# Causal attention, then two layers of windowed attention and gated feed-forward

A Trainium2 kernel in raw Bass, and a series of changes to it. Each change is traced through the code, then its result is given.

Five engines each run their own instruction stream, ordered by semaphores and by a barrier on `phase` between parts of the kernel. The local-attention part loops over `DEPTH` layers and `BATCH` batches in pairs of heads: `pe` forms products and transposes in PSUM banks, `act` copies high halves out and takes exponentials, `dve` subtracts to get low halves, and `pool` normalises queries and keys in `turn_qk`. The work is pipelined, so each layer runs a prologue on `first = (l, 0)` and the batch loop then continues from slot `AHEAD`. A `Signal` turns a batch and an index into an absolute semaphore value: `per` is the number of raises per batch, `over` the extra raises of a layer's prologue, and `credit` an amount added once at the start and also in `at`.

## The inputs

The reference program's inputs, by name, type and shape:

~~~text
L0_attn_x: float32 [8, 512, 128]
L0_attn_w_q: float32 [16, 64, 128]
L0_attn_w_k: float32 [16, 64, 128]
L0_attn_w_v: float32 [16, 64, 128]
L0_attn_w_o: float32 [1024, 128]
L0_ffn_wqkv: float32 [2, 128, 1536]
L0_ffn_q_scale: float32 [2, 64]
L0_ffn_k_scale: float32 [2, 64]
L0_ffn_wo: float32 [2, 512, 128]
L0_ffn_ln_g: float32 [2, 128]
L0_ffn_ln_b: float32 [2, 128]
L0_ffn_w1: float32 [2, 128, 682]
L0_ffn_b1: float32 [2, 682]
L0_ffn_w2: float32 [2, 341, 128]
L0_ffn_b2: float32 [2, 128]
~~~

## The kernel

This version passes the check below. Parts that the changes do not touch are left out, as marked.

~~~python
from contextlib import ExitStack
import numpy as np
import concourse.bass as bass
from concourse import mybir
F32 = mybir.dt.float32
F32R = mybir.dt.float32r
F16 = mybir.dt.float16
BF16 = mybir.dt.bfloat16
ALU = mybir.AluOpType
ACT = mybir.ActivationFunctionType
AX = mybir.AxisListType
P = 128
BATCH, T, C = 8, 512, 128
NT = T // P
H, DK = 16, 64
PAIRS = H // 2
DEPTH = 2
LH, LD = 8, 64
LPAIRS = LH // 2
INNER = LH * LD
WINDOW = 64
HID = int(C * 4 * 2 / 3)
HC = [(0, 128), (128, 128), (256, HID - 256)]
EPS = 1e-5
MASKED = -1e30
SW = [P * (j + 1) for j in range(NT)]
SO = [sum(SW[:j]) for j in range(NT)]
SCORES = sum(SW)
TG = [[(0, 0), (0, 1), (1, 1), (0, 2)], [(1, 2), (2, 2), (0, 3), (1, 3)], [(2, 3), (3, 3)]]
TG_NEEDS = [max(j for _, j in blks) for blks in TG]
TO = {blk: 512 * g + P * n for g, blks in enumerate(TG) for n, blk in enumerate(blks)}
POOL_STEPS = 5
AHEAD = 3
class Signal:
    def __init__(self, nc, ctx, name, per, credit=0, over=0):
        self.sem, self.per, self.credit, self.over = ctx.enter_context(nc.semaphore(name)), per, credit, over
    def at(self, it, n):
        if isinstance(it, tuple):
            l, b = it
            return l * (BATCH * self.per + self.over) + b * self.per + (n + self.credit)
        return it * self.per + (n + self.credit)
class Steps:
    def __init__(self, eng, raised):
        self.eng, self.raised, self.n, self.it = eng, raised, 0, 0
    def start(self, it):
        self.it, self.n = it, 0
    def did(self, ins):
        ins.then_inc(self.raised.sem, 1)
        self.n += 1
    def settle(self):
        self.eng.wait_ge(self.raised.sem, self.raised.at(self.it, self.n))
    def end(self):
        assert self.n == self.raised.per, (self.n, self.raised.per)
def sandwich(nc, x, w_q, w_k, w_v, w_o, wqkv, q_scale, k_scale, wo, ln_g, ln_b, w1, b1, w2, b2,
             ident_c, causal_c, band_c, rope_cos_c, rope_sin_c, out):
    ctx = ExitStack()
    with ctx:
        def sb(name, shape, dt=F32):
            return ctx.enter_context(nc.sbuf_tensor(name, shape, dt))
        def sem(name):
            return ctx.enter_context(nc.semaphore(name))
        def sig(name, per, credit=0, over=0):
            return Signal(nc, ctx, name, per, credit, over)
        bank = [ctx.enter_context(nc.psum_tensor(f"bank{i}", [P, 512], F32)) for i in range(6)]
        wide = ctx.enter_context(nc.psum_tensor("wide", [P, 1024], F32))
# ... lines 66 to 123 left out
        osb = ysb[:, :, :, :, :].rearrange("p a j e n -> p a (j e n)")
        ot = [mid[n][:, :].rearrange("p (c t) -> p c t", c=LPAIRS) for n in range(2)]
        hs = sb("hs", [P, NT, C])
        gel = prob[:, 0, 0:1024].rearrange("p (a n) -> p a n", a=2)
# ... lines 128 to 138 left out
        v_ps, v_hi, v_lo = sig("v_ps", 8), sig("v_hi", 8), sig("v_lo", 8)
        z_ps, z_hi, z_lo = sig("z_ps", H), sig("z_hi", H), sig("z_lo", H)
        s_ps, s_max, s_exp = sig("scores_ps", H * NT), sig("scores_max", H * NT), sig("probs_ready", H * NT, H * NT)
        pt_ps, pt_hi, pt_lo = sig("pt_ps", 3 * H), sig("pt_hi", 3 * H), sig("pt_lo", 3 * H, 3 * H)
        y_ps, y_norm = sig("y_ps", PAIRS), sig("y_norm", PAIRS, PAIRS)
        yt_ps, yt_hi, yt_lo = sig("yt_ps", PAIRS), sig("yt_hi", PAIRS), sig("yt_lo", PAIRS)
        a_ps, a_sb, a_back = sig("a_ps", 1), sig("a_sb", 1), sig("a_back", 1)
        r_step = sig("r_step", 2 * NT, over=7)
        o_step = sig("o_step", NT)
        p_step = sig("p_step", POOL_STEPS * NT, POOL_STEPS, over=3 * POOL_STEPS)
        bxs, bxt_ps = sig("bxs", 16, over=16), sig("bxt_ps", 1, over=1)
        bh_hi, bh_lo = sig("bh_hi", 2, over=2), sig("bh_lo", 2, over=2)
        bqk_ps, bv_ps, bsq = sig("bqk_ps", NT, over=4), sig("bv_ps", NT, over=3), sig("bsq", NT, over=4)
        bssq = sig("bssq", NT, 1, over=3)
        brot, bqk = sig("brot", NT, over=3), sig("bqk", NT, over=3)
        bqt_ps, bqt_hi = sig("bqt_ps", NT, over=2), sig("bqt_hi", 3 * NT, over=6)
        bqt_lo = sig("bqt_lo", 3 * NT, over=6)
        bv_hi, bv_lo = sig("bv_hi", 4 * NT, over=12), sig("bv_lo", 4 * NT, 4, over=12)
        bs_ps, bmax, bexp = sig("bs_ps", 16, over=4), sig("bmax", 16, over=4), sig("bexp", 32, 4, over=8)
        bpt_ps, bpt_hi, bpt_lo = sig("bpt_ps", 16, over=3), sig("bpt_hi", 16, over=3), sig("bpt_lo", 16, 2, over=3)
        by_ps, by_norm = sig("by_ps", NT), sig("by_norm", NT, NT)
        bot_ps, bot_hi, bot_lo = sig("bot_ps", NT), sig("bot_hi", NT), sig("bot_lo", NT)
        bo_ps, bo_sb, bo_back, bx = sig("bo_ps", 1), sig("bo_sb", 1), sig("bo_back", 1), sig("bx", 1, 1)
        c_step = sig("c_step", NT * 2)
        chs, chs_dma, chn = sig("chs", 1), sig("chs_dma", 32), sig("chn", NT, NT)
        ct_ps, ct_hi, ct_lo = sig("ct_ps", 1), sig("ct_hi", 1), sig("ct_lo", 1)
        cg_ps, ca_ps, cgel, cu = sig("cg_ps", 3), sig("ca_ps", 3), sig("cgel", 3), sig("cu", 3, 3)
        cu_hi, cu_lo = sig("cu_hi", 3), sig("cu_lo", 3)
        co_ps, co_sb, co_back, cx = sig("co_ps", 1), sig("co_sb", 1), sig("co_back", 1), sig("cx", 1, 1)
# ... lines 168 to 172 left out
        def hold(eng, semaphore, value):
            eng.wait_ge(semaphore, value)
            eng.sem_inc(held, 1)
        def barrier(eng, n):
            eng.drain().then_inc(phase, 1)
            hold(eng, phase, n * 5)
# ... lines 179 to 194 left out
        def inverse_root(pool, root, it, k):
            pool.wait_ge(root[0].sem, root[0].at(it, k + 1))
            pool.tensor_tensor(rstd[:, :], vare[:, :], mhalf[:, 0:NT], ALU.pow).then_inc(root[1].sem, 1)
        def three(pe, acc, left, right, start=True, stop=True):
            pe.matmul(acc, left[0], right[0], start=start, stop=False)
            pe.matmul(acc, left[0], right[1], start=False, stop=False)
            return pe.matmul(acc, left[1], right[0], start=False, stop=stop)
        def cut(pair, f):
            return [f(t) for t in pair]
        block = ctx.enter_context(nc.Block())
# ... lines 205 to 228 left out
                def layer(w, pattern="o a b -> (o a) b", **kw):
                    return w[bass.ds(l, 1)].rearrange(pattern, **kw)
# ... lines 231 to 265 left out
        def _(pool):
# ... lines 267 to 278 left out
            with pool.Fori(0, DEPTH) as l:
# ... lines 280 to 289 left out
                def turn_qk(it, j):
                    steps = Steps(pool, p_step)
                    steps.start(it)
                    steps.n = POOL_STEPS * j
                    pool.wait_ge(bsq.sem, bsq.at(it, j + 1))
                    squares = sq.rearrange("p (h d) -> p h d", d=LD)
                    for w in (LD // 2, LD // 4):
                        steps.did(pool.tensor_tensor(squares[:, :, 0:w], squares[:, :, 0:w], squares[:, :, w:2 * w], ALU.add))
                        if w == LD // 2:
                            steps.settle()
                    pool.wait_ge(brot.sem, brot.at(it, j + 1))
                    steps.did(pool.tensor_tensor(qk[j % 2][:, :], rot_a[:, :], rot_b[:, :], ALU.add))
                    hold(pool, bssq.sem, bssq.at(it, j + 1))
                    steps.did(pool.tensor_scalar(ssqc[:, :], ssq[:, :], 1e-24, None, ALU.max))
                    steps.settle()
                    steps.did(pool.tensor_tensor(rnorm[:, :], ssqc[:, :], mhalf[:, :], ALU.pow))
                    steps.settle()
                    assert steps.n == POOL_STEPS * (j + 1)
                    v = qk[j % 2][:, :].rearrange("p (h d) -> p h d", d=LD)
                    pool.tensor_tensor(v, v, rnorm[:, :, None].to_broadcast([P, 2 * LH, LD]),
                                       ALU.mult).then_inc(bqk.sem, 1)
                for j in range(3):
                    turn_qk((l, 0), j)
                with pool.Fori(0, BATCH) as b:
                    for j in range(3, 3 + NT):
                        turn_qk((l, b), j)
                barrier(pool, l * 3 + 4)
                with pool.Fori(0, BATCH) as b:
                    it = l * BATCH + b
                    pool.wait_ge(chn.sem, chn.at(it, 0))
                    pool.tensor_copy(hs[:, :, 0:C // 2], xf[:, bass.ds(b * NT, NT), 0:C // 2]).then_inc(chs.sem, 1)
                    inverse_root(pool, c_root, it, 0)
                    for n in range(3):
                        rows = HC[n][1]
# ... lines 324 to 330 left out
        def _(act):
            def copy(dst, src):
                return act.activation(dst, src, ACT.Copy)
# ... lines 334 to 347 left out
            def a_exp(b, h, j):
                n = h * NT + j
                act.wait_ge(s_max.sem, s_max.at(b, n + 1))
                act.activation(prob[:, h % 2, SO[j]:SO[j] + SW[j]], bank[n % 3][:, 0:SW[j]], ACT.Exp,
                               bias=negmax[:, h % 2, j:j + 1],
                               accum_out=rsum[:, h // 2 % 2, h % 2, j:j + 1]).then_inc(s_exp.sem, 1)
            def a_pt(b, h, g):
                n = 3 * h + g
                w = P * len(TG[g])
                act.wait_ge(pt_ps.sem, pt_ps.at(b, n + 1))
                copy(pt[0][:, h % 2, 512 * g:512 * g + w], bank[3 + n % 2][:, 0:w]).then_inc(pt_hi.sem, 1)
            def a_z(b, h):
                act.wait_ge(z_ps.sem, z_ps.at(b, h + 1))
                copy(zt[0][:, h % 2, :], bank[5][:, :]).then_inc(z_hi.sem, 1)
            def a_yt(b, p):
                act.wait_ge(yt_ps.sem, yt_ps.at(b, p + 1))
                copy(yt[0][:, :], bank[5][:, :]).then_inc(yt_hi.sem, 1)
            def a_xt(b):
                act.wait_ge(xt_ps.sem, xt_ps.at(b, 1))
                copy(xt[0][:, :], bank[5][:, :]).then_inc(xt_hi.sem, 1)
            def a_v(b, groups):
                for g in groups:
                    act.wait_ge(v_ps.sem, v_ps.at(b, g + 1))
                    copy(vv[0][:, g // 2, 512 * (g % 2):512 * (g % 2) + 512], bank[g % 3][:, :]).then_inc(v_hi.sem, 1)
# ... lines 372 to 402 left out
            def b_exp(it, j, p):
                q = j * LPAIRS + p
                act.wait_ge(bmax.sem, bmax.at(it, q + 1))
                m0 = 1 if j % NT == 0 else 0
                w = LD * (3 - m0)
                for e in range(2):
                    act.activation(lprob[:, q % 2, m0:3, e, :],
                                   bank[q % 2][:, e * w:(e + 1) * w].rearrange("p (m n) -> p m n", n=LD), ACT.Exp,
                                   bias=lneg[:, q % 4, e:e + 1],
                                   accum_out=lsum[:, j % 2, 2 * p + e:2 * p + e + 1]).then_inc(bexp.sem, 1)
            def b_pt(it, j, p):
                q = j * LPAIRS + p
                m0 = 1 if j % NT == 0 else 0
                act.wait_ge(bpt_ps.sem, bpt_ps.at(it, q + 1))
                copy(lpt[0][:, q % 2, m0:3, :].rearrange("p m n -> p (m n)"),
                     bank[2 + 2 * (q % 2)][:, m0 * P:3 * P]).then_inc(bpt_hi.sem, 1)
            def b_sq(it, j):
                act.wait_ge(bqk_ps.sem, bqk_ps.at(it, j + 1))
                act.wait_ge(bssq.sem, bssq.at(it, j))
                act.activation(sq[:, :], wide[:, :], ACT.Square).then_inc(bsq.sem, 1)
            def b_v(it, j):
                act.wait_ge(bv_ps.sem, bv_ps.at(it, j + 1))
                vp = bank[5][:, :].rearrange("p (c e n) -> p c e n", c=LPAIRS, e=2)
                for r in range(2):
                    for e in range(2):
                        copy(vb[0][DK * e:DK * e + DK, 2 * (j % NT) + r, :, DK * e:DK * e + DK],
                             vp[DK * r:DK * r + DK, :, e, :]).then_inc(bv_hi.sem, 1)
            def b_qt(it, j):
                act.wait_ge(bqt_ps.sem, bqt_ps.at(it, j + 1))
                copy(qt[0][:, j % 2, :, :].rearrange("p c n -> p (c n)"), wide[:, 0:512]).then_inc(bqt_hi.sem, 1)
                for e in range(2):
                    copy(kt[0][DK * e:DK * e + DK, :, e, P * (j % NT):P * (j % NT) + P],
                         wide[DK * e:DK * e + DK, 512:1024].rearrange("p (c n) -> p c n", c=LPAIRS)).then_inc(bqt_hi.sem, 1)
            def b_ot(it, j):
                act.wait_ge(bot_ps.sem, bot_ps.at(it, j + 1))
                copy(ot[0][:, :, P * j:P * j + P], bank[5][:, :].rearrange("p (c n) -> p c n", c=LPAIRS)).then_inc(bot_hi.sem, 1)
            act.sem_inc(bexp.sem, bexp.credit)
            with act.Fori(0, DEPTH) as l:
                act.wait_ge(s_lw, (l + 1) * 16 * 21)
                copy(wl[0][:, :], raw_qkv).then_inc(lay_act, 1)
                copy(wol[0][:, :, :], raw_wo).then_inc(lay_act, 1)
                copy(w2l[0][:, 0:2, :], raw_w2[:, 0:2, :]).then_inc(lay_act, 1)
                copy(w2l[0][0:HC[2][1], 2, :], raw_w2[0:HC[2][1], 2, :]).then_inc(lay_act, 1)
                act.wait_ge(lay_dve, l * 16 + 1)
                copy(w1l[0][:, :], w1g[:, :]).then_inc(lay_act, 1)
                barrier(act, l * 3 + 3)
                def b_xt(it, b):
                    act.wait_ge(bxt_ps.sem, bxt_ps.at(it, b + 1))
                    copy(xt[0][0:DK, :], bank[5][0:DK, :]).then_inc(bh_hi.sem, 1)
                    copy(xt[0][DK:P, 1:T], bank[5][DK:P, 0:T - 1]).then_inc(bh_hi.sem, 1)
                first = (l, 0)
                def slot(it, j, p):
                    b_pt(it, j, p)
                    b_exp(it, *divmod(j * LPAIRS + p + 1, LPAIRS))
                    if p == 0:
                        b_v(it, j + 2)
                    if p == 1:
                        b_qt(it, j + 1)
                        if j == 1:
                            b_xt(it, 1)
                    if p == 2:
                        if j == NT:
                            b_ot(it, NT - 1)
                        b_sq(it, j + 3)
                    if p == 3:
                        if j:
                            b_ot(it, j - 1)
                b_xt(first, 0)
                b_sq(first, 0)
                b_v(first, 0)
                b_sq(first, 1)
                b_v(first, 1)
                b_qt(first, 0)
                b_sq(first, 2)
                b_exp(first, 0, 0)
                for n in range(AHEAD):
                    slot(first, *divmod(n, LPAIRS))
                with act.Fori(0, BATCH) as b:
                    it = (l, b)
                    for n in range(AHEAD, AHEAD + NT * LPAIRS):
                        slot(it, *divmod(n, LPAIRS))
                    act.wait_ge(bo_ps.sem, bo_ps.at(it, 1))
                    copy(tail[:, :], bank[5][:, :]).then_inc(bo_sb.sem, 1)
                barrier(act, l * 3 + 4)
# ... lines 487 to 490 left out
                    def c_uhi(n):
                        rows = HC[n][1]
                        act.wait_ge(cu.sem, cu.at(it, n + 1))
                        copy(ut[0][0:rows, n, :], ugl[0:rows, n % 2, :]).then_inc(cu_hi.sem, 1)
# ... lines 495 to 506 left out
        def _(dve):
# ... lines 508 to 521 left out
            barrier(dve, 1)
            def low(dst, full, high):
                return dve.tensor_tensor(dst, full, high.bitcast(F32) if high.dtype == F32R else high, ALU.subtract)
            def a_max(b, h, j):
                n = h * NT + j
                dve.wait_ge(s_ps.sem, s_ps.at(b, n + 1))
                dve.tensor_reduce(negmax[:, h % 2, j:j + 1], bank[n % 3][:, 0:SW[j]], AX.X, ALU.max,
                                  negate=True).then_inc(s_max.sem, 1)
            def a_pt(b, h, g):
                n = 3 * h + g
                w = P * len(TG[g])
                dve.wait_ge(pt_hi.sem, pt_hi.at(b, n + 1))
                low(pt[1][:, h % 2, 512 * g:512 * g + w], bank[3 + n % 2][:, 0:w],
                    pt[0][:, h % 2, 512 * g:512 * g + w]).then_inc(pt_lo.sem, 1)
            def a_z(b, h):
                dve.wait_ge(z_hi.sem, z_hi.at(b, h + 1))
                low(zt[1][:, h % 2, :], bank[5][:, :], zt[0][:, h % 2, :]).then_inc(z_lo.sem, 1)
            def a_norm(b, p, steps):
                dve.wait_ge(y_ps.sem, y_ps.at(b, p + 1))
                steps.did(dve.reciprocal(rinv[:, :, :], rsum[:, p % 2, :, :]))
                steps.settle()
                dve.tensor_tensor(ysb[:, p % 2, :, :, :].rearrange("p j e n -> p e j n"),
                                  wide[:, 0:512].rearrange("p (e j n) -> p e j n", e=2, j=NT),
                                  rinv[:, :, :, None].to_broadcast([P, 2, NT, DK]), ALU.mult).then_inc(y_norm.sem, 1)
            def a_yt(b, p):
                dve.wait_ge(yt_hi.sem, yt_hi.at(b, p + 1))
                low(yt[1][:, :], bank[5][:, :], yt[0][:, :]).then_inc(yt_lo.sem, 1)
            dve.sem_inc(pt_lo.sem, pt_lo.credit)
            dve.sem_inc(y_norm.sem, y_norm.credit)
            def a_xt(b):
                dve.wait_ge(xt_hi.sem, xt_hi.at(b, 1))
                low(xt[1][:, :], bank[5][:, :], xt[0][:, :]).then_inc(xt_lo.sem, 1)
            def a_v(b, groups):
                for g in groups:
                    dve.wait_ge(v_hi.sem, v_hi.at(b, g + 1))
                    v = [t[:, g // 2, 512 * (g % 2):512 * (g % 2) + 512] for t in vv]
                    low(v[1], bank[g % 3][:, :], v[0]).then_inc(v_lo.sem, 1)
            def ahead(b):
                nsteps = Steps(dve, n_step)
                nsteps.start(b)
                layer_norm(dve, nsteps, lambda j: x1[:, bass.ds(b * NT + j, 1), :].rearrange("p o c -> p (o c)"),
                           n_root, b, 0, lambda j: xh[:, j, :], xh_ready)
                nsteps.end()
# ... lines 565 to 573 left out
                def tile_of(t):
                    return lambda j: t[:, bass.ds(b * NT + j, 1), :].rearrange("p o c -> p (o c)")
# ... lines 576 to 617 left out
            def b_rot(it, j, part):
                src = wide[:, :].rearrange("p (a h d) -> p a h d", a=2, h=LH)
                ra = rot_a[:, :].rearrange("p (a h d) -> p a h d", a=2, h=LH)
                rb = rot_b[:, :].rearrange("p (a h d) -> p a h d", a=2, h=LH)
                def table(f, lo, hi):
                    return ropes[:, f, j % NT, :, None, lo:hi].to_broadcast([P, 2, LH, hi - lo])
                if part == 0:
                    dve.wait_ge(bsq.sem, bsq.at(it, j + 1))
                    dve.wait_ge(p_step.sem, p_step.at(it, POOL_STEPS * j - 2))
                    dve.tensor_tensor(ra, src, table(0, 0, LD), ALU.mult).then_inc(r_step.sem, 1)
                else:
                    dve.tensor_tensor(rb[:, :, :, 0:half], src[:, :, :, half:LD], table(1, 0, half),
                                      ALU.mult).then_inc(r_step.sem, 1)
                    dve.wait_ge(r_step.sem, r_step.at(it, 2 * j + 2))
                    dve.tensor_tensor(rb[:, :, :, half:LD], src[:, :, :, 0:half], table(1, half, LD),
                                      ALU.mult).then_inc(brot.sem, 1)
            def b_ssq(it, j):
                dve.wait_ge(p_step.sem, p_step.at(it, POOL_STEPS * j + 2))
                squares = sq.rearrange("p (h d) -> p h d", d=LD)
                dve.tensor_reduce(ssq[:, :], squares[:, :, 0:LD // 4], AX.X, ALU.add).then_inc(bssq.sem, 1)
            def b_max(it, j, p):
                q = j * LPAIRS + p
                w = P if j % NT == 0 else P + WINDOW
                dve.wait_ge(bs_ps.sem, bs_ps.at(it, q + 1))
                dve.tensor_reduce(lneg[:, q % 4, :], bank[q % 2][:, 0:2 * w].rearrange("p (e n) -> p e n", e=2),
                                  AX.X, ALU.max, negate=True).then_inc(bmax.sem, 1)
            def b_pt(it, j, p):
                q = j * LPAIRS + p
                m0 = 1 if j % NT == 0 else 0
                dve.wait_ge(bpt_hi.sem, bpt_hi.at(it, q + 1))
                v = [t[:, q % 2, m0:3, :].rearrange("p m n -> p (m n)") for t in lpt]
                low(v[1], bank[2 + 2 * (q % 2)][:, m0 * P:3 * P], v[0]).then_inc(bpt_lo.sem, 1)
            def b_v(it, j):
                dve.wait_ge(bv_hi.sem, bv_hi.at(it, 4 * j + 4))
                vp = bank[5][:, :].rearrange("p (c e n) -> p c e n", c=LPAIRS, e=2)
                for r in range(2):
                    for e in range(2):
                        v = [t[DK * e:DK * e + DK, 2 * (j % NT) + r, :, DK * e:DK * e + DK] for t in vb]
                        low(v[1], vp[DK * r:DK * r + DK, :, e, :], v[0]).then_inc(bv_lo.sem, 1)
            def b_qt(it, j):
                dve.wait_ge(bqt_hi.sem, bqt_hi.at(it, 3 * j + 3))
                q = [t[:, j % 2, :, :].rearrange("p c n -> p (c n)") for t in qt]
                low(q[1], wide[:, 0:512], q[0]).then_inc(bqt_lo.sem, 1)
                for e in range(2):
                    k = [t[DK * e:DK * e + DK, :, e, P * (j % NT):P * (j % NT) + P] for t in kt]
                    low(k[1], wide[DK * e:DK * e + DK, 512:1024].rearrange("p (c n) -> p c n", c=LPAIRS), k[0]).then_inc(bqt_lo.sem, 1)
            def b_ot(it, j):
                dve.wait_ge(bot_hi.sem, bot_hi.at(it, j + 1))
                o = [t[:, :, P * j:P * j + P] for t in ot]
                low(o[1], bank[5][:, :].rearrange("p (c n) -> p c n", c=LPAIRS), o[0]).then_inc(bot_lo.sem, 1)
            def b_norm(it, j, steps):
                dve.wait_ge(by_ps.sem, by_ps.at(it, j + 1))
                steps.did(dve.reciprocal(linv[:, :], lsum[:, j % 2, :]))
                steps.settle()
                dve.tensor_tensor(osb[:, j % 2, :].rearrange("p (h d) -> p h d", d=LD),
                                  ypart[:, :].rearrange("p (h d) -> p h d", d=LD),
                                  linv[:, :, None].to_broadcast([P, LH, LD]), ALU.mult).then_inc(by_norm.sem, 1)
            for s in (bssq, bv_lo, bpt_lo, by_norm, bx, chn, cu, cx):
                dve.sem_inc(s.sem, s.credit)
            bsteps, csteps, dsteps = Steps(dve, o_step), Steps(dve, c_step), Steps(dve, d_step)
            with dve.Fori(0, DEPTH) as l:
# ... lines 679 to 685 left out
                for k, (full, pair) in enumerate(((raw_qkv, cut(wl, lambda t: t[:, :])),
# ... lines 687 to 690 left out
                    dve.wait_ge(lay_act, l * 5 + (k + 1))
                    low(pair[1], full, pair[0]).then_inc(lay_dve, 1)
                    n += 1
                dve.wait_ge(lay_pe, l + 1)
# ... lines 695 to 702 left out
                barrier(dve, l * 3 + 3)
                def b_xt(it, b):
                    dve.wait_ge(bh_hi.sem, bh_hi.at(it, 2 * b + 2))
                    low(xt[1][0:DK, :], bank[5][0:DK, :], xt[0][0:DK, :]).then_inc(bh_lo.sem, 1)
                    low(xt[1][DK:P, 1:T], bank[5][DK:P, 0:T - 1], xt[0][DK:P, 1:T]).then_inc(bh_lo.sem, 1)
                first = (l, 0)
                def slot(it, j, p):
                    b_max(it, *divmod(j * LPAIRS + p + 1, LPAIRS))
                    b_pt(it, j, p)
                    if p == 0:
                        if j:
                            b_norm(it, j - 1, bsteps)
                        b_ssq(it, j + 2)
                        b_v(it, j + 2)
                    if p == 1:
                        b_qt(it, j + 1)
                        if j == 1:
                            b_xt(it, 1)
                    if p == 2:
                        if j == NT:
                            b_ot(it, NT - 1)
                        b_rot(it, j + 3, 0)
                    if p == 3:
                        b_rot(it, j + 3, 1)
                        if j:
                            b_ot(it, j - 1)
                b_xt(first, 0)
                for j in range(2):
                    b_rot(first, j, 0)
                    b_rot(first, j, 1)
                    b_v(first, j)
                    b_ssq(first, j)
                b_qt(first, 0)
                b_rot(first, 2, 0)
                b_rot(first, 2, 1)
                b_max(first, 0, 0)
                for n in range(AHEAD):
                    slot(first, *divmod(n, LPAIRS))
                with dve.Fori(0, BATCH) as b:
                    it = (l, b)
                    bsteps.start(it)
                    here = bass.ds(b * NT, NT)
                    for n in range(AHEAD, AHEAD + NT * LPAIRS):
                        slot(it, *divmod(n, LPAIRS))
                    bsteps.end()
                    dve.wait_ge(bo_back.sem, bo_back.at(it, 1))
                    dve.tensor_tensor(xf[:, here, :], bank[5][:, :].rearrange("p (j c) -> p j c", j=NT),
                                      xf[:, here, :], ALU.add).then_inc(bx.sem, 1)
                barrier(dve, l * 3 + 4)
                with dve.Fori(0, BATCH) as b:
# ... lines 753 to 759 left out
                    dve.wait_ge(ct_hi.sem, ct_hi.at(it, 1))
                    low(xt[1][:, :], bank[5][:, :], xt[0][:, :]).then_inc(ct_lo.sem, 1)
                    for n in range(3):
                        rows = HC[n][1]
# ... lines 764 to 783 left out
        def _(pe):
# ... lines 785 to 796 left out
            def a_z(b, h, first_free):
                pe.wait_ge(*first_free)
                three(pe, bank[5][:, :], cut(mh, lambda t: t[:, h, :]), cut(xt, lambda t: t[:, :])).then_inc(z_ps.sem, 1)
            def a_scores(b, h, j):
                n = h * NT + j
                if n >= 3:
                    pe.wait_ge(s_exp.sem, s_exp.at(b, n - 2))
                if n == 0:
                    pe.wait_ge(v_lo.sem, v_lo.at(b, 8))
                if j == 0:
                    pe.wait_ge(z_lo.sem, z_lo.at(b, h + 1))
                acc = bank[n % 3]
                z = cut(zt, lambda t: t[:, h % 2, P * j:P * j + P])
                three(pe, acc[:, 0:SW[j]], z, cut(xt, lambda t: t[:, 0:SW[j]]), stop=False)
                pe.matmul(acc[:, SW[j] - P:SW[j]], ident16[:, :], causal[:, :], start=False, stop=True).then_inc(s_ps.sem, 1)
            def a_turn(b, h, g):
                n = 3 * h + g
                pe.wait_ge(s_exp.sem, s_exp.at(b, NT * h + TG_NEEDS[g] + 1))
                pe.wait_ge(pt_lo.sem, pt_lo.at(b, n - 1))
                for k, (i, j) in enumerate(TG[g]):
                    mm = pe.transpose(bank[3 + n % 2][:, P * k:P * k + P],
                                      prob[:, h % 2, SO[j] + P * i:SO[j] + P * i + P], ident[:, :])
                mm.then_inc(pt_ps.sem, 1)
# ... lines 820 to 831 left out
            def a_yturn(b, p, first_free):
                pe.wait_ge(*first_free)
                pe.wait_ge(y_norm.sem, y_norm.at(b, p + 1))
                for j in range(NT):
                    mm = pe.transpose(bank[5][:, P * j:P * j + P],
                                      ysb[:, p % 2, j, :, :].rearrange("p e n -> p (e n)"), ident[:, :])
                mm.then_inc(yt_ps.sem, 1)
            def a_out(b, p):
                pe.wait_ge(yt_lo.sem, yt_lo.at(b, p + 1))
                mm = three(pe, wide[:, 512:1024], cut(wog, lambda t: t[:, p, :]), cut(yt, lambda t: t[:, :]),
                           start=p == 0, stop=p == PAIRS - 1)
                if p == PAIRS - 1:
                    mm.then_inc(a_ps.sem, 1)
            def a_xt(b):
                pe.wait_ge(xh_ready.sem, xh_ready.at(b, NT))
                for j in range(NT):
                    mm = pe.transpose(bank[5][:, P * j:P * j + P], xh[:, j, :], ident[:, :])
                mm.then_inc(xt_ps.sem, 1)
            def a_v(b, groups):
                for g in groups:
                    if g == 0:
                        pe.wait_ge(xt_lo.sem, xt_lo.at(b, 1))
                    if g >= 3:
                        pe.wait_ge(v_lo.sem, v_lo.at(b, g - 2))
                    i, n0 = g // 2, 512 * (g % 2)
                    three(pe, bank[g % 3][:, :], cut(xt, lambda t: t[:, P * i:P * i + P]),
                          cut(wv, lambda t: t[:, n0:n0 + 512])).then_inc(v_ps.sem, 1)
            a_xt(0)
            a_v(0, range(8))
# ... lines 861 to 901 left out
            barrier(pe, 2)
            def b_qk(it, j):
                h = cut(xt, lambda t: t[:, P * (j % NT):P * (j % NT) + P])
                if j == 1:
                    pe.wait_ge(brot.sem, brot.at(it, 1))
                elif j >= 2:
                    pe.wait_ge(bqt_lo.sem, bqt_lo.at(it, 3 * (j - 1)))
                for n in range(2):
                    mm = three(pe, wide[:, 512 * n:512 * n + 512], h, cut(wl, lambda t: t[:, 512 * n:512 * n + 512]))
                mm.then_inc(bqk_ps.sem, 1)
            def b_v(it, j):
                h = cut(xt, lambda t: t[:, P * (j % NT):P * (j % NT) + P])
                if j in (1, 2):
                    pe.wait_ge(bv_lo.sem, bv_lo.at(it, 4 * j))
                elif j == 3:
                    pe.wait_ge(bx.sem, bx.at(it, 0))
                elif j > 3:
                    pe.wait_ge(bot_lo.sem, bot_lo.at(it, j - 3))
                three(pe, bank[5][:, :], h, cut(wl, lambda t: t[:, 1024:1536])).then_inc(bv_ps.sem, 1)
            def b_turn(it, j):
                pe.wait_ge(bqk.sem, bqk.at(it, j + 1))
                pe.wait_ge(brot.sem, brot.at(it, j + 2))
                for n in range(8):
                    mm = pe.transpose(wide[:, P * n:P * n + P], qk[j % 2][:, P * n:P * n + P], ident[:, :])
                mm.then_inc(bqt_ps.sem, 1)
            def b_scores(it, j, p):
                q = j * LPAIRS + p
                if p == 0:
                    pe.wait_ge(bqt_lo.sem, bqt_lo.at(it, 3 * j + 3))
                pe.wait_ge(bexp.sem, bexp.at(it, 2 * q - 2))
                k0, w = (0, P) if j % NT == 0 else (P * (j % NT) - WINDOW, P + WINDOW)
                acc = bank[q % 2][:, 0:2 * w].rearrange("p (e n) -> p e n", e=2)
                three(pe, acc, cut(qt, lambda t: t[:, j % 2, p, :]), cut(kt, lambda t: t[:, p, :, k0:k0 + w]), stop=False)
                pe.matmul(acc, ident16[:, :], band[:, :, P + WINDOW - w:], start=False, stop=True).then_inc(bs_ps.sem, 1)
            def b_pt(it, j, p):
                q = j * LPAIRS + p
                m0 = 1 if j % NT == 0 else 0
                pe.wait_ge(bexp.sem, bexp.at(it, 2 * q + 2))
                pe.wait_ge(bpt_lo.sem, bpt_lo.at(it, q - 1))
                for m in range(m0, 3):
                    mm = pe.transpose(bank[2 + 2 * (q % 2)][:, P * m:P * m + P],
                                      lprob[:, q % 2, m, :, :].rearrange("p e n -> p (e n)"), ident[:, :])
                mm.then_inc(bpt_ps.sem, 1)
            def b_pv(it, j, p):
                q = j * LPAIRS + p
                m0 = 1 if j % NT == 0 else 0
                pe.wait_ge(bpt_lo.sem, bpt_lo.at(it, q + 1))
                pe.wait_ge(bv_lo.sem, bv_lo.at(it, 4 * j + 4))
                if p == 0:
                    pe.wait_ge(by_norm.sem, by_norm.at(it, j))
                for m in range(m0, 3):
                    mm = three(pe, ypart[:, P * p:P * p + P], cut(lpt, lambda t: t[:, q % 2, m, :]),
                               cut(vb, lambda t: t[:, 2 * (j % NT) - 1 + m, p, :]), start=m == m0, stop=m == 2)
                if p == LPAIRS - 1:
                    mm.then_inc(by_ps.sem, 1)
            def b_ot(it, j):
                pe.wait_ge(by_norm.sem, by_norm.at(it, j + 1))
                if j:
                    pe.wait_ge(bv_lo.sem, bv_lo.at(it, 4 * (j + 4)))
                for n in range(LPAIRS):
                    mm = pe.transpose(bank[5][:, P * n:P * n + P], osb[:, j % 2, P * n:P * n + P], ident[:, :])
                mm.then_inc(bot_ps.sem, 1)
            with pe.Fori(0, DEPTH) as l:
                pe.wait_ge(s_lw, (l + 1) * 16 * 21)
                for n in range(6):
                    r0, rows = HC[n % 3]
                    r0 += HID * (n // 3)
                    mm = pe.matmul(bank[0][0:rows, n:n + 1], raw_w1[:, r0:r0 + rows], cols[:, 1:2], start=True, stop=True)
                mm.then_inc(lay_pe, 1)
                barrier(pe, l * 3 + 3)
                def b_xt(it, b):
                    hold(pe, bxs.sem, bxs.at(it, 16 * b + 16))
                    for j in range(NT):
                        mm = pe.transpose(bank[5][:, P * j:P * j + P], xs[:, j, :], ident[:, :])
                    mm.then_inc(bxt_ps.sem, 1)
                first = (l, 0)
                def slot(it, j, p):
                    b_scores(it, *divmod(j * LPAIRS + p + 1, LPAIRS))
                    b_pt(it, j, p)
                    if p == 0:
                        if j:
                            b_pv(it, j - 1, LPAIRS - 1)
                        b_v(it, j + 2)
                        b_turn(it, j + 1)
                    if p == 1:
                        b_pv(it, j, 0)
                        if j == 1:
                            pe.wait_ge(bv_lo.sem, bv_lo.at(it, 16))
                            b_xt(it, 1)
                        if j == NT:
                            b_ot(it, NT - 1)
                    if p == 2:
                        if 1 < j < NT:
                            b_ot(it, j - 1)
                        b_pv(it, j, 1)
                        if j == NT:
                            pe.wait_ge(bot_lo.sem, bot_lo.at(it, NT))
                            for n in range(LPAIRS):
                                mm = three(pe, bank[5][:, :], cut(wol, lambda t: t[:, n, :]), cut(ot, lambda t: t[:, n, :]),
                                           start=n == 0, stop=n == LPAIRS - 1)
                            mm.then_inc(bo_ps.sem, 1)
                        if j == 1:
                            pe.wait_ge(bh_lo.sem, bh_lo.at(it, 4))
                            b_ot(it, 0)
                        b_qk(it, j + 3)
                    if p == 3:
                        b_pv(it, j, 2)
                b_xt(first, 0)
                pe.wait_ge(bh_lo.sem, bh_lo.at(first, 2))
                b_qk(first, 0)
                b_v(first, 0)
                b_qk(first, 1)
                b_v(first, 1)
                b_turn(first, 0)
                b_qk(first, 2)
                b_scores(first, 0, 0)
                for n in range(AHEAD):
                    slot(first, *divmod(n, LPAIRS))
                with pe.Fori(0, BATCH) as b:
                    it = (l, b)
                    for n in range(AHEAD, AHEAD + NT * LPAIRS):
                        slot(it, *divmod(n, LPAIRS))
                    pe.wait_ge(bo_sb.sem, bo_sb.at(it, 1))
                    for j in range(NT):
                        mm = pe.transpose(bank[5][:, P * j:P * j + P], tail[:, P * j:P * j + P], ident[:, :])
                    mm.then_inc(bo_back.sem, 1)
                barrier(pe, l * 3 + 4)
                with pe.Fori(0, BATCH) as b:
                    it = l * BATCH + b
                    pe.wait_ge(chn.sem, chn.at(it, NT))
                    pe.wait_ge(cx.sem, cx.at(it, 0))
# ... lines 1033 to 1036 left out
                    for n in range(3):
# ... lines 1038 to 1040 left out
                        for a, s in ((HID, cg_ps), (0, ca_ps)):
                            acc = bank[(0 if a else 2) + n % 2][0:rows, :]
                            three(pe, acc, cut(w1l, lambda t: t[:, a + r0:a + r0 + rows]),
                                  cut(xt, lambda t: t[:, :])).then_inc(s.sem, 1)
                    for n in range(3):
                        rows = HC[n][1]
                        pe.wait_ge(cu_lo.sem, cu_lo.at(it, n + 1))
                        mm = three(pe, bank[4][:, :], cut(w2l, lambda t: t[0:rows, n, :]),
                                   cut(ut, lambda t: t[0:rows, n, :]), start=n == 0, stop=n == 2)
                    mm.then_inc(co_ps.sem, 1)
# ... lines 1051 to 1055 left out
def rope_tables():
    f = np.float32
    half = np.arange(0, LD, 2, dtype=f)
    t = np.arange(T, dtype=f)
    freqs = t[:, None] * (f(1.0) / f(10000.0) ** (half / f(LD)))[None, :]
    power = (t - T // 2) / f(WINDOW // 2)
    scale = ((half + f(0.4 * LD)) / f(1.4 * LD))[None, :] ** power[:, None]
    both = lambda a: np.concatenate([a, a], axis=-1)
    cos, sin, scale = both(np.cos(freqs)), both(np.sin(freqs)), both(scale)
    sin[:, :LD // 2] *= -1
    return [np.stack([a * scale * f(8.0), a / scale], axis=1).astype(f) for a in (cos, sin)]
def constants():
    i, c = np.arange(P)[:, None], np.arange(P + WINDOW)[None, :]
    causal = np.where(np.arange(P)[None, :] > i, MASKED, 0.0).astype(np.float32)
    band = np.where((c >= i) & (c <= i + WINDOW), 0.0, MASKED).astype(np.float32)
    cos, sin = rope_tables()
    return {"ident": np.eye(P, dtype=np.float32), "causal": causal, "band": np.concatenate([band, band], axis=1),
            "rope_cos": cos, "rope_sin": sin}
_INS = ["L0_attn_x", "L0_attn_w_q", "L0_attn_w_k", "L0_attn_w_v", "L0_attn_w_o", "L0_ffn_wqkv", "L0_ffn_q_scale",
        "L0_ffn_k_scale", "L0_ffn_wo", "L0_ffn_ln_g", "L0_ffn_ln_b", "L0_ffn_w1", "L0_ffn_b1", "L0_ffn_w2", "L0_ffn_b2"]
def kernel(**inputs):
# ... lines 1077 to 1081 left out
    for name, a in given.items():
        a = np.ascontiguousarray(a)
        arrays[f"in_{name}"] = a
        args.append(nc.dram_tensor(f"in_{name}", a.shape, mybir.dt.from_np(a.dtype), kind="ExternalInput").ap())
    args.append(nc.dram_tensor("out_0", (BATCH, T, C), F32, kind="ExternalOutput").ap())
# ... lines 1087 to 1090 left out
~~~

## The check

Each version is built for the chip and then run in the instruction-level simulator with its race detector on. The run must end, and the outputs must be finite and agree with the reference within bounds. A version can fail by a data race (a PSUM bank conflict among them), a semaphore race, a deadlock, NaN or inf, wrong values, a read of memory that it has not written, or a refusal by the build. The simulator fills memory that was never written with NaN and refuses most reads of bytes that still belong to an earlier tile.

## Change 1, to the kernel above

~~~diff
--- before.py
+++ after.py
@@ -975,37 +975,39 @@
                         mm = pe.transpose(bank[5][:, P * j:P * j + P], xs[:, j, :], ident[:, :])
                     mm.then_inc(bxt_ps.sem, 1)
                 first = (l, 0)
-                def slot(it, j, p):
-                    b_scores(it, *divmod(j * LPAIRS + p + 1, LPAIRS))
-                    b_pt(it, j, p)
-                    if p == 0:
-                        if j:
-                            b_pv(it, j - 1, LPAIRS - 1)
-                        b_v(it, j + 2)
-                        b_turn(it, j + 1)
-                    if p == 1:
-                        b_pv(it, j, 0)
-                        if j == 1:
-                            pe.wait_ge(bv_lo.sem, bv_lo.at(it, 16))
-                            b_xt(it, 1)
-                        if j == NT:
-                            b_ot(it, NT - 1)
-                    if p == 2:
-                        if 1 < j < NT:
-                            b_ot(it, j - 1)
-                        b_pv(it, j, 1)
-                        if j == NT:
-                            pe.wait_ge(bot_lo.sem, bot_lo.at(it, NT))
-                            for n in range(LPAIRS):
-                                mm = three(pe, bank[5][:, :], cut(wol, lambda t: t[:, n, :]), cut(ot, lambda t: t[:, n, :]),
-                                           start=n == 0, stop=n == LPAIRS - 1)
-                            mm.then_inc(bo_ps.sem, 1)
-                        if j == 1:
-                            pe.wait_ge(bh_lo.sem, bh_lo.at(it, 4))
-                            b_ot(it, 0)
-                        b_qk(it, j + 3)
-                    if p == 3:
-                        b_pv(it, j, 2)
+                def stretch(it, j):
+                    if j:
+                        b_pv(it, j - 1, 2)
+                    b_scores(it, j, 2)
+                    b_pt(it, j, 0)
+                    if j:
+                        b_pv(it, j - 1, 3)
+                    b_v(it, j + 2)
+                    b_turn(it, j + 1)
+                    b_scores(it, j, 3)
+                    b_pt(it, j, 1)
+                    if j == 1:
+                        pe.wait_ge(bv_lo.sem, bv_lo.at(it, 16))
+                        b_xt(it, 1)
+                    elif j:
+                        b_ot(it, j - 1)
+                    b_pv(it, j, 0)
+                    b_pt(it, j, 2)
+                    if j == 1:
+                        pe.wait_ge(bh_lo.sem, bh_lo.at(it, 4))
+                    b_qk(it, j + 3)
+                    b_scores(it, j + 1, 0)
+                    if j == 1:
+                        b_ot(it, 0)
+                    if j == NT:
+                        pe.wait_ge(bot_lo.sem, bot_lo.at(it, NT))
+                        for n in range(LPAIRS):
+                            mm = three(pe, bank[5][:, :], cut(wol, lambda t: t[:, n, :]), cut(ot, lambda t: t[:, n, :]),
+                                       start=n == 0, stop=n == LPAIRS - 1)
+                        mm.then_inc(bo_ps.sem, 1)
+                    b_pt(it, j, 3)
+                    b_scores(it, j + 1, 1)
+                    b_pv(it, j, 1)
                 b_xt(first, 0)
                 pe.wait_ge(bh_lo.sem, bh_lo.at(first, 2))
                 b_qk(first, 0)
@@ -1015,12 +1017,12 @@
                 b_turn(first, 0)
                 b_qk(first, 2)
                 b_scores(first, 0, 0)
-                for n in range(AHEAD):
-                    slot(first, *divmod(n, LPAIRS))
+                b_scores(first, 0, 1)
+                stretch(first, 0)
                 with pe.Fori(0, BATCH) as b:
                     it = (l, b)
-                    for n in range(AHEAD, AHEAD + NT * LPAIRS):
-                        slot(it, *divmod(n, LPAIRS))
+                    for j in range(1, NT + 1):
+                        stretch(it, j)
                     pe.wait_ge(bo_sb.sem, bo_sb.at(it, 1))
                     for j in range(NT):
                         mm = pe.transpose(bank[5][:, P * j:P * j + P], tail[:, P * j:P * j + P], ident[:, :])
~~~

The change replaces `pe`'s per-pair `slot` with a per-tile `stretch` that issues `b_scores` two pairs ahead and reorders `b_pt`, `b_pv` and `b_ot`. Two things are to be checked: whether `b_pv(it, j, 1)` has read its half of `lpt` before `b_pt(it, j, 3)` lets that half be refilled, and whether `bs_ps` and `bpt_ps` are raised per layer as often as their `over` counts state.

In `stretch`, `b_pt(it, j, 3)` is followed by `b_scores(it, j + 1, 1)` and then by `b_pv(it, j, 1)`. Pairs 1 and 3 both have `q % 2` equal to 1, so both use `lpt[0][:, 1]`. The last transpose of `b_pt(it, j, 3)` raises `bpt_ps`, and `act` copies pair 3 into that half after `act.wait_ge(bpt_ps.sem, bpt_ps.at(it, q + 1))`. In `stretch(first, 0)` the raise stands ahead of four score matmuls and the six matmuls of `b_pv(first, 0, 1)`. The Trainium skill's TensorE page has matmuls complete in program order, so the raise covers earlier reads only. The copy into `lpt[0]` is unordered against pair 1's product, which still reads it: a data race.

The counts hold a second fault. Before the batch loop `b_scores` runs six times against `over=4`, and `b_pt` four times against `over=3`. Layer 0 raises 134 and 132, while `at` bases layer 1 on 132 and 131, so waits there pass early. The `lpt` race is met first, in layer 0.

Verdict: it fails with a data race.

Result: the version failed with a data race.

~~~text
RaceCondition: Single-core race (core 0)
WRITE(lpt_hi) without proper synchronization with prior op READ(lpt_hi) which is PE instruction #8410, but this WRITE is only synchronized with PE instructions through #8404.
Prior Instruction I-5152 :  PE Matmult out=[dt.float32@bank3_set+128:[[512, 128], [1, 128]]] in=[dt.float16@v_lo_set+128:[[4096, 128], [1, 128]], dt.float16@lpt_hi_set+512:[[768, 128], [1, 128]]] start_tensor_calc=False stop_tensor_calc=False tile_size=(128, 128) tile_position=(0, 0) 
Current Instruction I-1379 : ACT Activation wait:S[bpt_ps]>=R[Activation_tmp_1376] out=[dt.float16@lpt_hi_set+512:[[768, 128], [1, 256]]] in=[dt.float32@bank4_set+128:[[512, 128], [1, 256]], 0, 1, 0] func=ActivationFunctionType.Copy  update:S[bpt_hi]++1
~~~

## Change 2, to the kernel above

~~~diff
--- before.py
+++ after.py
@@ -415,14 +415,14 @@
                 m0 = 1 if j % NT == 0 else 0
                 act.wait_ge(bpt_ps.sem, bpt_ps.at(it, q + 1))
                 copy(lpt[0][:, q % 2, m0:3, :].rearrange("p m n -> p (m n)"),
-                     bank[2 + 2 * (q % 2)][:, m0 * P:3 * P]).then_inc(bpt_hi.sem, 1)
+                     bank[2][:, m0 * P:3 * P]).then_inc(bpt_hi.sem, 1)
             def b_sq(it, j):
                 act.wait_ge(bqk_ps.sem, bqk_ps.at(it, j + 1))
                 act.wait_ge(bssq.sem, bssq.at(it, j))
                 act.activation(sq[:, :], wide[:, :], ACT.Square).then_inc(bsq.sem, 1)
             def b_v(it, j):
                 act.wait_ge(bv_ps.sem, bv_ps.at(it, j + 1))
-                vp = bank[5][:, :].rearrange("p (c e n) -> p c e n", c=LPAIRS, e=2)
+                vp = bank[4][:, :].rearrange("p (c e n) -> p c e n", c=LPAIRS, e=2)
                 for r in range(2):
                     for e in range(2):
                         copy(vb[0][DK * e:DK * e + DK, 2 * (j % NT) + r, :, DK * e:DK * e + DK],
@@ -457,16 +457,15 @@
                     if p == 0:
                         b_v(it, j + 2)
                     if p == 1:
+                        if j == NT:
+                            b_ot(it, NT - 1)
                         b_qt(it, j + 1)
                         if j == 1:
                             b_xt(it, 1)
                     if p == 2:
-                        if j == NT:
-                            b_ot(it, NT - 1)
+                        if 1 <= j < NT:
+                            b_ot(it, j - 1)
                         b_sq(it, j + 3)
-                    if p == 3:
-                        if j:
-                            b_ot(it, j - 1)
                 b_xt(first, 0)
                 b_sq(first, 0)
                 b_v(first, 0)
@@ -646,10 +645,10 @@
                 m0 = 1 if j % NT == 0 else 0
                 dve.wait_ge(bpt_hi.sem, bpt_hi.at(it, q + 1))
                 v = [t[:, q % 2, m0:3, :].rearrange("p m n -> p (m n)") for t in lpt]
-                low(v[1], bank[2 + 2 * (q % 2)][:, m0 * P:3 * P], v[0]).then_inc(bpt_lo.sem, 1)
+                low(v[1], bank[2][:, m0 * P:3 * P], v[0]).then_inc(bpt_lo.sem, 1)
             def b_v(it, j):
                 dve.wait_ge(bv_hi.sem, bv_hi.at(it, 4 * j + 4))
-                vp = bank[5][:, :].rearrange("p (c e n) -> p c e n", c=LPAIRS, e=2)
+                vp = bank[4][:, :].rearrange("p (c e n) -> p c e n", c=LPAIRS, e=2)
                 for r in range(2):
                     for e in range(2):
                         v = [t[DK * e:DK * e + DK, 2 * (j % NT) + r, :, DK * e:DK * e + DK] for t in vb]
@@ -715,17 +714,17 @@
                         b_ssq(it, j + 2)
                         b_v(it, j + 2)
                     if p == 1:
+                        if j == NT:
+                            b_ot(it, NT - 1)
                         b_qt(it, j + 1)
                         if j == 1:
                             b_xt(it, 1)
                     if p == 2:
-                        if j == NT:
-                            b_ot(it, NT - 1)
+                        if 1 <= j < NT:
+                            b_ot(it, j - 1)
                         b_rot(it, j + 3, 0)
                     if p == 3:
                         b_rot(it, j + 3, 1)
-                        if j:
-                            b_ot(it, j - 1)
                 b_xt(first, 0)
                 for j in range(2):
                     b_rot(first, j, 0)
@@ -911,13 +910,8 @@
                 mm.then_inc(bqk_ps.sem, 1)
             def b_v(it, j):
                 h = cut(xt, lambda t: t[:, P * (j % NT):P * (j % NT) + P])
-                if j in (1, 2):
-                    pe.wait_ge(bv_lo.sem, bv_lo.at(it, 4 * j))
-                elif j == 3:
-                    pe.wait_ge(bx.sem, bx.at(it, 0))
-                elif j > 3:
-                    pe.wait_ge(bot_lo.sem, bot_lo.at(it, j - 3))
-                three(pe, bank[5][:, :], h, cut(wl, lambda t: t[:, 1024:1536])).then_inc(bv_ps.sem, 1)
+                pe.wait_ge(bv_lo.sem, bv_lo.at(it, 4 * (j - 1) + 4))
+                three(pe, bank[4][:, :], h, cut(wl, lambda t: t[:, 1024:1536])).then_inc(bv_ps.sem, 1)
             def b_turn(it, j):
                 pe.wait_ge(bqk.sem, bqk.at(it, j + 1))
                 pe.wait_ge(brot.sem, brot.at(it, j + 2))
@@ -937,9 +931,9 @@
                 q = j * LPAIRS + p
                 m0 = 1 if j % NT == 0 else 0
                 pe.wait_ge(bexp.sem, bexp.at(it, 2 * q + 2))
-                pe.wait_ge(bpt_lo.sem, bpt_lo.at(it, q - 1))
+                pe.wait_ge(bpt_lo.sem, bpt_lo.at(it, q))
                 for m in range(m0, 3):
-                    mm = pe.transpose(bank[2 + 2 * (q % 2)][:, P * m:P * m + P],
+                    mm = pe.transpose(bank[2][:, P * m:P * m + P],
                                       lprob[:, q % 2, m, :, :].rearrange("p e n -> p (e n)"), ident[:, :])
                 mm.then_inc(bpt_ps.sem, 1)
             def b_pv(it, j, p):
@@ -957,7 +951,7 @@
             def b_ot(it, j):
                 pe.wait_ge(by_norm.sem, by_norm.at(it, j + 1))
                 if j:
-                    pe.wait_ge(bv_lo.sem, bv_lo.at(it, 4 * (j + 4)))
+                    pe.wait_ge(bot_lo.sem, bot_lo.at(it, j))
                 for n in range(LPAIRS):
                     mm = pe.transpose(bank[5][:, P * n:P * n + P], osb[:, j % 2, P * n:P * n + P], ident[:, :])
                 mm.then_inc(bot_ps.sem, 1)
@@ -981,19 +975,16 @@
                     if p == 0:
                         if j:
                             b_pv(it, j - 1, LPAIRS - 1)
+                        if j == 1:
+                            pe.wait_ge(bx.sem, bx.at(it, 0))
+                            b_xt(it, 1)
                         b_v(it, j + 2)
                         b_turn(it, j + 1)
                     if p == 1:
+                        if j >= 2:
+                            b_ot(it, j - 1)
                         b_pv(it, j, 0)
-                        if j == 1:
-                            pe.wait_ge(bv_lo.sem, bv_lo.at(it, 16))
-                            b_xt(it, 1)
-                        if j == NT:
-                            b_ot(it, NT - 1)
                     if p == 2:
-                        if 1 < j < NT:
-                            b_ot(it, j - 1)
-                        b_pv(it, j, 1)
                         if j == NT:
                             pe.wait_ge(bot_lo.sem, bot_lo.at(it, NT))
                             for n in range(LPAIRS):
@@ -1003,6 +994,7 @@
                         if j == 1:
                             pe.wait_ge(bh_lo.sem, bh_lo.at(it, 4))
                             b_ot(it, 0)
+                        b_pv(it, j, 1)
                         b_qk(it, j + 3)
                     if p == 3:
                         b_pv(it, j, 2)
~~~

The change moves the `b_v` product to `bank[4]`, puts all `b_pt` transposes in `bank[2]`, and moves `b_xt` and `b_ot` within the slots. Two things are to be checked: whether `xt` holds the current batch until `b_v(it, 3)` has read it, and whether each write of `bank[5]` by `b_xt`, `b_ot` and the `wol` product follows the last read of its earlier contents.

`pe` issues `b_xt(it, 1)` ahead of `b_v(it, 3)` in slot j = 1, p = 0, but it writes only `bank[5]`. `act` writes `xt[0]` in its `b_xt` at p = 1, after its `b_v(it, 3)` at p = 0 has waited for `bv_ps.at(it, 4)`. The last matmul of `pe`'s `b_v(it, 3)` raises that value, and the Trainium skill's TensorE page has matmuls complete in program order. `dve` writes `xt[1]` after `bh_hi.at(it, 4)`, which `act`'s copies raise. Both halves therefore keep the batch until it is read.

On `bank[5]`, `b_xt` waits for `bx.at(it, 0)`, the previous batch's residual add; in batch 0 the earlier contents were drained by `bh_lo.at(first, 2)`. `b_ot(it, 0)` follows `bh_lo.at(it, 4)`, so both `low` reads and the copies before them are done. Later `b_ot` calls wait for `bot_lo.at(it, j)`, the `wol` product for `bot_lo.at(it, NT)`, the `tail` transposes for `bo_sb`. `act` and `dve` run `b_xt` and each `b_ot` in the same order as `pe`, so every raise arrives. For `bank[4]` and `bank[2]`, `b_v` waits for `4 * j` on `bv_lo` and `b_pt` for `q` on `bpt_lo`, which are the `low` reads of every earlier product and transpose.

Verdict: it passes the check.

Result: the version passed the check.

## Change 3, on top of change 2

~~~diff
--- before.py
+++ after.py
@@ -150,12 +150,12 @@
         bh_hi, bh_lo = sig("bh_hi", 2, over=2), sig("bh_lo", 2, over=2)
         bqk_ps, bv_ps, bsq = sig("bqk_ps", NT, over=4), sig("bv_ps", NT, over=3), sig("bsq", NT, over=4)
         bssq = sig("bssq", NT, 1, over=3)
-        brot, bqk = sig("brot", NT, over=3), sig("bqk", NT, over=3)
+        brot, bqk = sig("brot", NT, over=3), sig("bqk", NT, over=4)
         bqt_ps, bqt_hi = sig("bqt_ps", NT, over=2), sig("bqt_hi", 3 * NT, over=6)
         bqt_lo = sig("bqt_lo", 3 * NT, over=6)
         bv_hi, bv_lo = sig("bv_hi", 4 * NT, over=12), sig("bv_lo", 4 * NT, 4, over=12)
         bs_ps, bmax, bexp = sig("bs_ps", 16, over=4), sig("bmax", 16, over=4), sig("bexp", 32, 4, over=8)
-        bpt_ps, bpt_hi, bpt_lo = sig("bpt_ps", 16, over=3), sig("bpt_hi", 16, over=3), sig("bpt_lo", 16, 2, over=3)
+        bpt_ps, bpt_hi, bpt_lo = sig("bpt_ps", 16, over=3), sig("bpt_hi", 16, over=3), sig("bpt_lo", 16, 1, over=3)
         by_ps, by_norm = sig("by_ps", NT), sig("by_norm", NT, NT)
         bot_ps, bot_hi, bot_lo = sig("bot_ps", NT), sig("bot_hi", NT), sig("bot_lo", NT)
         bo_ps, bo_sb, bo_back, bx = sig("bo_ps", 1), sig("bo_sb", 1), sig("bo_back", 1), sig("bx", 1, 1)
~~~

The change raises the `over` count of `bqk` from 3 to 4 and lowers the credit of `bpt_lo` from 2 to 1. Two things are to be checked: whether `turn_qk` can reach every `bqk` value that `b_turn` awaits in the second layer without needing that `b_turn` first, and whether the `bpt_lo` waits still admit `b_pt` only when `bank[2]` is free.

`turn_qk` runs 3 + 8 * 4 = 35 times in layer 0, while `at` now bases layer 1 on 36. There `b_turn(it, t)` therefore awaits turn t + 1. That turn needs `b_sq`, `b_rot` and `b_ssq` of tile t + 1. In the loop `pe` calls `b_turn(it, j + 1)` at p = 0 of slot j; `b_sq(it, j + 2)` and `b_rot(it, j + 2, 1)` belong to slot j - 1, and `dve` runs `b_ssq(it, j + 2)` at p = 0 of slot j, behind scores, `b_pt` and `b_pv` that `pe` issued earlier. In the prologue, `b_ssq(first, 1)` stands behind `b_v(first, 1)`, which `pe` issues before `b_turn(first, 0)`. The last value awaited is 36 + 28 + 6 = 70, and two layers raise 70. No wait needs its own `b_turn`.

The credit of `bpt_lo` enters both `at` and `dve.sem_inc(s.sem, s.credit)`, so 1 cancels. `bpt_lo.at(it, q)` needs the `low` of all 16 * b + q earlier pairs of the layer, each behind `act`'s copy through `bpt_hi`. The smallest index is 0, which the credit covers after the barrier. `bank[2]` is free at each `b_pt`.

Verdict: it passes the check.

Result: the version passed the check.

## Change 4, on top of change 3

~~~diff
--- before.py
+++ after.py
@@ -145,12 +145,12 @@
         a_ps, a_sb, a_back = sig("a_ps", 1), sig("a_sb", 1), sig("a_back", 1)
         r_step = sig("r_step", 2 * NT, over=7)
         o_step = sig("o_step", NT)
-        p_step = sig("p_step", POOL_STEPS * NT, POOL_STEPS, over=3 * POOL_STEPS)
+        p_step = sig("p_step", POOL_STEPS * NT, POOL_STEPS, over=4 * POOL_STEPS)
         bxs, bxt_ps = sig("bxs", 16, over=16), sig("bxt_ps", 1, over=1)
         bh_hi, bh_lo = sig("bh_hi", 2, over=2), sig("bh_lo", 2, over=2)
         bqk_ps, bv_ps, bsq = sig("bqk_ps", NT, over=4), sig("bv_ps", NT, over=3), sig("bsq", NT, over=4)
         bssq = sig("bssq", NT, 1, over=3)
-        brot, bqk = sig("brot", NT, over=3), sig("bqk", NT, over=4)
+        brot, bqk = sig("brot", NT, over=3), sig("bqk", NT, over=3)
         bqt_ps, bqt_hi = sig("bqt_ps", NT, over=2), sig("bqt_hi", 3 * NT, over=6)
         bqt_lo = sig("bqt_lo", 3 * NT, over=6)
         bv_hi, bv_lo = sig("bv_hi", 4 * NT, over=12), sig("bv_lo", 4 * NT, 4, over=12)
@@ -308,10 +308,10 @@
                     v = qk[j % 2][:, :].rearrange("p (h d) -> p h d", d=LD)
                     pool.tensor_tensor(v, v, rnorm[:, :, None].to_broadcast([P, 2 * LH, LD]),
                                        ALU.mult).then_inc(bqk.sem, 1)
-                for j in range(3):
+                for j in range(4):
                     turn_qk((l, 0), j)
                 with pool.Fori(0, BATCH) as b:
-                    for j in range(3, 3 + NT):
+                    for j in range(4, 4 + NT):
                         turn_qk((l, b), j)
                 barrier(pool, l * 3 + 4)
                 with pool.Fori(0, BATCH) as b:
~~~

The change makes `pool` run four `turn_qk` calls ahead of its batch loop instead of three, sets the `over` of `p_step` to four turns, and returns that of `bqk` to 3. Two things are to be checked: whether `bsq`, `brot` and `bssq` are raised often enough in a layer for the last `turn_qk` to finish before the barrier, and whether the `bqk` raises per layer match its `over`.

`pool` now makes 4 + 8 * 4 = 36 turns in a layer. `act` raises `bsq` 36 times: tiles 0 to 3 in the prologue, four per batch after that. `dve` raises `brot` only in part 1 of `b_rot`: three times in the prologue and once at p = 3 of slots 0 to 3 in each batch, 3 + 32 = 35. The batch loop stops at slot j = 4, p = 2, so tile 7 of the last batch gets part 0 alone. In batch 7 of layer 0, `turn_qk((l, b), 7)` passes `bsq`, does its two folds and waits for `brot.at(it, 8)` = 28 + 8 = 36, with 35 raised. The next `b_rot` belongs to layer 1, behind `barrier(dve, l * 3 + 4)`. That barrier needs `phase` at 20; with `pool` missing it stays at 19. `pool` waits for `dve`, and `dve` for `pool`: deadlock.

`bssq` also ends at 35 real raises, but its wait stands after that of `brot`. The `over=3` of `bqk` would not match 36 raises either; layer 1, where that counts, is never entered.

Verdict: it deadlocks.

Result: the version deadlocked.

~~~text
DeadlockException: Deadlock detected!
simulate(): machine quiescent with 6 timeline(s) still parked — deadlock:
  The program has branches, so an instruction said to be still to come may never run.
  Core 0: PE is stuck at I-5788 (EventSemaphore): phase (Sem100) is 19 and must be >= 20. PL I-314 (Drain, just after kernel.py:288) adds 1 on each pass of its loop, and PL is stuck in that loop at I-518; 14 more instructions would add to it.
  Core 0: SP is stuck at I-195 (EventSemaphore): phase (Sem100) is 19 and must be >= 20. PL I-314 (Drain, just after kernel.py:288) adds 1 on each pass of its loop, and PL is stuck in that loop at I-518; 14 more instructions would add to it.
[cut]
~~~

## Change 5, on top of change 3

~~~diff
--- before.py
+++ after.py
@@ -150,7 +150,7 @@
         bh_hi, bh_lo = sig("bh_hi", 2, over=2), sig("bh_lo", 2, over=2)
         bqk_ps, bv_ps, bsq = sig("bqk_ps", NT, over=4), sig("bv_ps", NT, over=3), sig("bsq", NT, over=4)
         bssq = sig("bssq", NT, 1, over=3)
-        brot, bqk = sig("brot", NT, over=3), sig("bqk", NT, over=4)
+        brot, bqk = sig("brot", NT, over=3), sig("bqk", NT, over=3)
         bqt_ps, bqt_hi = sig("bqt_ps", NT, over=2), sig("bqt_hi", 3 * NT, over=6)
         bqt_lo = sig("bqt_lo", 3 * NT, over=6)
         bv_hi, bv_lo = sig("bv_hi", 4 * NT, over=12), sig("bv_lo", 4 * NT, 4, over=12)
~~~

The change sets the `over` count of `bqk` from 4 back to 3 and alters nothing else. Two things are to be checked: whether `turn_qk` raises `bqk` exactly `BATCH * NT + 3` times in a layer, so that `b_turn` reads a finished `qk[j % 2]` in both layers, and whether the waits in `b_turn` keep `wide` intact until `b_sq` and `b_rot` have read it.

Each call of `turn_qk` raises `bqk` once, on its last multiplication. `pool` calls it three times for `first` tiles 0 to 2 and four times in each of 8 batches, 35 = `BATCH * NT + 3`. With `over=3`, layer 1 is based on 35, so `bqk.at(it, j + 1)` is met exactly by the end of turn j in both layers. `turn_qk` rewrites `qk[j % 2]` for tile j + 2 only after that tile's `brot`, which follows `b_qk(it, j + 2)`; that call waits for `bqt_lo` of tile j, hence for `b_turn(it, j)`. So `b_turn` reads a finished buffer.

When `b_turn(it, j)` runs, `wide` holds the product of tile j + 1. `pe.wait_ge(brot.sem, brot.at(it, j + 2))` waits for that tile's last rotation. Part 0 of `b_rot` waits for `bsq`, so `b_sq` has read `wide`; the last operation waits for `r_step.at(it, 2 * j + 2)`, so the two earlier reads are done. `brot` also rises 35 times per layer, and the largest wait in a layer is 28 + 7 = 35. All readers precede the overwrite.

Verdict: it passes the check.

Result: the version passed the check.
